# A change to a kernel

A Trainium2 kernel in Tile. Each change is traced through the code before it is run; then its result is given, and at the end why.

## The inputs

From the reference program:

~~~python
kernel_name = 'mk_gnn_resnorm_d1_gnn_r8_220b8f'
_drawn_inputs = setup_inputs
def setup_inputs(seed: int=0):
    np.random.seed(seed)
    _w = jnp.asarray
    def _rec_inputs():
        import jax
        import jax.numpy as jnp
        _gk = jax.random.key(seed)
        x = -0.0005121 + 1.001 * jax.random.normal(jax.random.fold_in(_gk, 1), (6250, 64), jnp.float32)
        _s = jax.random.randint(jax.random.fold_in(_gk, 2), (100000,), 0, 6250, jnp.int32)
        _d = jax.random.randint(jax.random.fold_in(_gk, 3), (100000,), 0, 6250, jnp.int32)
        _loop = jnp.arange(6250, dtype=jnp.int32)
        src = jnp.concatenate([_s, _d, _loop])
        dst = jnp.concatenate([_d, _s, _loop])
        _o = jnp.argsort(dst, stable=True)
        src = src[_o]
        dst = dst[_o]
        edge_attr_64 = -8.16379e-05 + 0.999858 * jax.random.normal(jax.random.fold_in(_gk, 11), (206250, 64), jnp.float32)
        return (x, src, dst, edge_attr_64)
    x, src, dst, edge_attr_64 = _rec_inputs()
    def _L0_gnn_setup():
        import jax, jax.numpy as jnp
        import numpy as np
        N = 6250
        EG = 200000
        IN = 64
        OUT = 64
        H = 4
        D = OUT // H
        key = jax.random.key(seed)
        ks = jax.random.split(key, 12)
        s = 1.0 / np.sqrt(IN)
        return {'x': jax.random.normal(ks[0], (N, IN), jnp.float32), 'edge_attr': jax.random.normal(ks[1], (EG, IN), jnp.float32), 'edge_index': jax.random.randint(ks[2], (2, EG), 0, N, jnp.int32), 'Wq': jax.random.uniform(ks[3], (OUT, IN), jnp.float32, -s, s), 'bq': jax.random.uniform(ks[4], (OUT,), jnp.float32, -s, s), 'Wk': jax.random.uniform(ks[5], (OUT, IN), jnp.float32, -s, s), 'bk': jax.random.uniform(ks[6], (OUT,), jnp.float32, -s, s), 'We': jax.random.uniform(ks[7], (OUT, IN), jnp.float32, -s, s), 'be': jax.random.uniform(ks[8], (OUT,), jnp.float32, -s, s), 'Wv': jax.random.uniform(ks[9], (OUT, IN), jnp.float32, -s, s), 'bv': jax.random.uniform(ks[10], (OUT,), jnp.float32, -s, s)}
    _L0_gnn_all = _L0_gnn_setup()
    _L0_gnn_in = {k: v for k, v in _L0_gnn_all.items() if k in ('Wq', 'bq', 'Wk', 'bk', 'We', 'be', 'Wv', 'bv')}
    del _L0_gnn_all
    return {'x': x, 'src': src, 'dst': dst, 'edge_attr_64': edge_attr_64, 'L0_gnn_Wq': _L0_gnn_in['Wq'], 'L0_gnn_bq': _L0_gnn_in['bq'], 'L0_gnn_Wk': _L0_gnn_in['Wk'], 'L0_gnn_bk': _L0_gnn_in['bk'], 'L0_gnn_We': _L0_gnn_in['We'], 'L0_gnn_be': _L0_gnn_in['be'], 'L0_gnn_Wv': _L0_gnn_in['Wv'], 'L0_gnn_bv': _L0_gnn_in['bv']}
def setup_inputs(seed=0):
    import zlib
    import numpy as np
    out = dict(_drawn_inputs(seed))
    spreads = {}
    factors = {'L0_gnn_bq': 2.919}
    for name, (base, spread) in spreads.items():
        noise = np.random.default_rng([zlib.crc32(name.encode()), seed]).standard_normal(out[name].shape)
        drawn = base * np.exp(spread * noise) if base else spread * noise
        out[name] = jnp.asarray(drawn.astype(out[name].dtype))
    for name, factor in factors.items():
        out[name] = (out[name] * factor).astype(out[name].dtype)
    return out
~~~

## The kernel

This version passes the check below. Parts that the changes do not touch are left out, as marked.

~~~python
from contextlib import ExitStack
import concourse.bass as bass
import concourse.tile as tile
from concourse import mybir
from concourse._compat import with_exitstack
F32 = mybir.dt.float32
BF16 = mybir.dt.bfloat16
I32 = mybir.dt.int32
AF = mybir.ActivationFunctionType
OP = mybir.AluOpType
AX = mybir.AxisListType
P = 128
N = 6250
C = 64
H = 4
D = C // H
E = 206250
T = -(-E // P)
G = 8
NG = -(-T // G)
STEPS = [(g, 2) for g in range(0, NG - 8, 2)] + [(g, 1) for g in range(NG - 8, NG)]
NS = len(STEPS)
NR2 = 112
ONES = NS - 8
WHOLE = NS - 2
LG = 2
RG = 16
NB = 50
NR = P * NB
RING = 8
STEP = 31
SLACK = 27
BATCHES = 16, 32, 42, 47
STORES = 16, 32, 42, 47, 48, 49
KEYS = 26 * 8
KEYBUFS = 2
W = 42
CB = 10
KVB = 5
TB = 4
PAD = N
SPARE = N + 1
TABLES = 4
BIG = N // P
REST = N - BIG * P
def tiles_of(g):
    return min(G, T - g * G)
def tiles_in(s):
    return sum(tiles_of(g) for g in groups_of(s))
def groups_of(s):
    return range(STEPS[s][0], STEPS[s][0] + STEPS[s][1])
BATCH = 4
UNITS = NB // 2
MOST = 5
LEAD = 6
XG = 5
def first_unit(g):
    return UNITS * ((g - LEAD) // 3) + (0, 9, 17)[(g - LEAD) % 3]
def when(k):
    return max(g for g in range(LEAD + 3 * k // UNITS + 3) if first_unit(g) <= k)
LAST = max(m for m in range(1, NG) if when(UNITS * m - 1) + 8 < NG)
BEGIN = [when(UNITS * m) for m in range(LAST)]
READY = [when(UNITS * m + UNITS - 1) for m in range(LAST)]
PICKED = [(READY[m] + 4, READY[m] + 5) for m in range(LAST)]
ALL_PICKED = {g for pair in PICKED for g in pair}
assert len(ALL_PICKED) == 2 * LAST and min(ALL_PICKED) > XG
assert all(BEGIN[m + 1] > BEGIN[m] + 1 for m in range(LAST - 1))
def place_of(g):
    s = max(s for s in range(NS) if STEPS[s][0] <= g)
    return s, (g - STEPS[s][0]) * G
def is_picked(g, j):
    return g in ALL_PICKED and j >= tiles_of(g) - 2
BLOCKS = (RING, 24, 4), (24, 40, READY[0] + 4), (40, BIG + 1, READY[0] + 6)
def about_where(g):
    return STEP * g + g // 32
def layer_norm(nc, pool, acc, p, b):
    mean = pool.tile([P, b], F32, name="mean")[:p]
    nc.vector.tensor_reduce(mean, acc, axis=AX.X, op=OP.add)
    nc.vector.tensor_scalar(mean, mean, 1.0 / C, None, op0=OP.mult)
    nc.vector.tensor_sub(acc, acc, mean[:, :, None].to_broadcast([p, b, C]))
    sq = pool.tile([P, b, C], F32, name="sq")[:p]
    nc.scalar.activation(sq, acc, AF.Square)
    var = pool.tile([P, b], F32, name="var")[:p]
    nc.vector.tensor_reduce(var, sq, axis=AX.X, op=OP.add)
    nc.vector.tensor_scalar(var, var, 1.0 / C, 1e-5, op0=OP.mult, op1=OP.add)
    nc.scalar.activation(var, var, AF.Sqrt)
    nc.vector.reciprocal(var, var)
    nc.vector.tensor_mul(acc, acc, var[:, :, None].to_broadcast([p, b, C]))
@with_exitstack
def tile_gnn(ctx: ExitStack, tc: tile.TileContext, x, x_blocks, by_rows, xT, wT, bias, beT, weT, eT, src, src_rows, dst,
             dst_rows, out):
    nc = tc.nc
    consts = ctx.enter_context(tc.tile_pool(name="consts", bufs=1))
    dram = ctx.enter_context(tc.tile_pool(name="dram", bufs=1, space=bass.MemoryType.DRAM))
    ctx.enter_context(tc.manual_schedule())
    x_blocks = x_blocks.rearrange("p (b c) -> p b c", c=C)
    out = out.rearrange("p (b c) -> p b c", c=C)
    kv_tab = dram.tile([NR, 2 * C], F32, name="kv_tab")
    q3_tab = dram.tile([NR, 3 * C], BF16, name="q3_tab")
    key_tab = dram.tile([NR2, 2 * G * P], BF16, name="key_tab")
    kv_v = kv_tab.rearrange("(p b) c -> p b c", p=P)
    q3_v = q3_tab.rearrange("(p b) (i c) -> p b i c", p=P, i=3)
    src_i = consts.tile([P, T], I32, name="src_i")
    dst_i = consts.tile([P, T], I32, name="dst_i")
    kvs = [consts.tile([P, 2 * G, 2 * C], F32, name=f"kv{i}") for i in range(KVB)]
    def kv_of(g):
        s = max(s for s in range(NS) if STEPS[s][0] <= g)
        j = (g - STEPS[s][0]) * G
        return kvs[s % KVB][:, j:j + G, :]
    diff = consts.tile([P, P], I32, name="diff")
    nc.gpsimd.iota(diff, pattern=[[1, P]], base=0, channel_multiplier=-1)
    row_i = consts.tile([P, 1], I32, name="row_i")
    nc.gpsimd.iota(row_i, pattern=[[0, 1]], base=0, channel_multiplier=1)
    ident = consts.tile([P, P], F32, name="ident")
    ident_b = consts.tile([P, P], BF16, name="ident_b")
    row = consts.tile([P, 1], F32, name="row")
    row3 = consts.tile([P, 1], F32, name="row3")
    from_row = consts.tile([P, 1], F32, name="from_row")
    upper = consts.tile([P, 1], F32, name="upper")
    half_b = consts.tile([P, 1], BF16, name="half_b")
    row_b = consts.tile([P, 1], BF16, name="row_b")
    minus_row3 = consts.tile([P, 1], F32, name="minus_row3")
    one_p = consts.tile([P, 1], F32, name="one_p")
    ones_b = consts.tile([3, P], BF16, name="ones_b")
    key = consts.tile([P, T, 2], BF16, name="key")
    key_i = consts.tile([P, KEYS], I32, name="key_i")
    base = consts.tile([2, NR2], I32, name="base")
    above = consts.tile([P, 7, 32], F32, name="above")
    below = consts.tile([P, 7, 32], F32, name="below")
    n_wide = consts.tile([1, 1], I32, name="n_wide")
    we_sb = consts.tile([P, 2 * C], F32, name="we_sb")
    be_p = consts.tile([3, G, C], BF16, name="be_p")
    wkv = consts.tile([P, 2, 2 * C], F32, name="wkv")
    w2 = consts.tile([P, 2 * C], F32, name="w2")
    bkv_p = consts.tile([3, BATCH, 2 * C], BF16, name="bkv_p")
    parts = consts.tile([P, NB // 2, 3, 2, C], BF16, name="parts")
    be_col = consts.tile([P, 1], F32, name="be_col")
    acc = consts.tile([P, RING, C], F32, name="acc")
    loads = ctx.enter_context(tc.tile_pool(name="loads", bufs=4))
    windows = ctx.enter_context(tc.tile_pool(name="windows", bufs=8))
    B = BIG + 1
    y = consts.tile([P, B, C], F32, name="y")
    y_flat = y.rearrange("p b c -> p (b c)")
    early = y_flat.bitcast(BF16)
    early_to = [early[:3 * W, k * G * P:(k + 1) * G * P].rearrange("p (j e) -> p j e", j=G) for k in range(4)]
    early_from = early[:, 4 * G * P:4 * G * P + BATCH * P]
    early_odd = y_flat[:, 2 * G * P + BATCH * P // 2:][:, :BATCH * P].bitcast(I32)
    ET, QW, at = {}, {}, {}
    SRC, FROM, ODD, KB, TO = ({} for _ in range(5))
    def fetch_edges(q):
        lo, hi = q * LG * G // 2, min((q + 1) * LG * G, T) // 2
        et = loads.tile([P, LG * G // 2, P], F32, name="et")
        nc.sync.dma_start(et[:, :hi - lo, :], eT[:, lo:hi, :])
        for g in range(q * LG, min((q + 1) * LG, NG)):
            ET[g] = et[:, (g % LG) * G // 2:(g % LG + 1) * G // 2, :]
    def fetch_queries(g):
        if g % RG == 0:
            for i in range(2):
                _, vs = nc.values_load_multi_w_load_instructions(
                    base[i:i + 1, g // 2:(g + RG) // 2], engines=[mybir.EngineType.SP], min_val=0,
                    max_val=N, skip_runtime_bounds_check_because="the least of some destinations")
                for k, v in enumerate(vs):
                    at[g + 2 * k + i] = v
        QW[g] = windows.tile([3 * W, C], BF16, name="qw")
        nc.sync.dma_start(QW[g], q3_tab[bass.ds(at[g], W), :].rearrange("n (i c) -> (n i) c", i=3))
    def fetch_sources(m, pool):
        if m < LAST:
            SRC[m] = pool.tile([P, BATCH * P], I32, name="srcs")
            nc.sync.dma_start(SRC[m], src_rows[m:m + 1, :].to_broadcast([P, BATCH * P]))
    def sources(m, from_, odd):
        if m < LAST:
            FROM[m], ODD[m] = from_, odd
            nc.scalar.activation(FROM[m], SRC[m], AF.Identity, bias=from_row, scale=0.5)
            nc.vector.tensor_scalar(ODD[m], SRC.pop(m), 1, None, op0=OP.bitwise_and)
    def fetch_keys(g, pool):
        kb = pool.tile([3 * W, 2 * G * P], BF16, name="kb", bufs=KEYBUFS)
        for i in range(2):
            KB[g + i] = kb[:, i * G * P:(i + 1) * G * P]
        return nc.sync.dma_start(kb, key_tab[g // 2:g // 2 + 1, :].to_broadcast([3 * W, 2 * G * P]))
    def onehot_rows(g, to):
        n = tiles_of(g)
        TO[g] = to
        nc.scalar.activation(TO[g][:, :n, :],
                             KB.pop(g)[:, :n * P].rearrange("p (j e) -> p j e", j=n),
                             AF.Square, bias=minus_row3[:3 * W])
    def onehot_rows_rest(g):
        n = tiles_of(g)
        nc.scalar.activation(TO[g][:, :n, :], TO[g][:, :n, :], AF.Relu, bias=one_p[:3 * W],
                             scale=-1.0)
    def keys(t0):
        n = min(KEYS, T - t0)
        nc.vector.tensor_scalar(key_i[:, :n], dst_i[:, t0:t0 + n], P - 1, None, op0=OP.bitwise_and)
        nc.vector.tensor_copy(key[:, t0:t0 + n], key_i[:, :n, None].to_broadcast([P, n, 2]))
    def gather_kv(g, j):
        t = g * G + j
        return nc.gpsimd.indirect_dma_start(
            out=kv_of(g)[:, j, :], out_offset=None, in_=kv_tab[:, :],
            in_offset=bass.IndirectOffsetOnAxis(ap=src_i[:, t:t + 1], axis=0))
    def lots(s):
        some = []
        for g in groups_of(s):
            js = [j for j in range(tiles_of(g)) if not is_picked(g, j)]
            some += [(g, js[:len(js) // 2]), (g, js[len(js) // 2:])]
        return some
    def alone(some):
        return [(g, [j]) for g, js in some for j in js]
    def behind(ins, other):
        tc.add_manual_dep(ins.ins, other.ins.name, mybir.DependencyInfo(
            mybir.DependencyClass.Sync, mybir.DependencyReason.DATA), reason="lots")
    def gather(lot):
        (g, js), after = lot
        for j in js:
            ins = gather_kv(g, j)
            if j == js[0]:
                behind(ins, after)
    with tc.tile_pool(name="nodes", bufs=1) as nodes, \
            tc.tile_pool(name="chunks", bufs=2) as chunks, \
            tc.tile_pool(name="npsum", bufs=4, space=bass.MemoryType.PSUM) as npsum:
        about_i = nodes.tile([NG // 2, 2], I32, name="about_i")
        nc.gpsimd.iota(about_i, pattern=[[STEP, 2]], base=0, channel_multiplier=2 * STEP)
        from_i = nodes.tile([P, 7, 32], I32, name="from_i")
        nc.gpsimd.iota(from_i, pattern=[[32 * STEP + 1, 7], [STEP, 32]], base=P - SLACK,
                       channel_multiplier=0)
        over_i = nodes.tile([P, 6], I32, name="over_i")
        nc.gpsimd.iota(over_i, pattern=[[-16, 6]], base=-16, channel_multiplier=1)
        three_i = nodes.tile([P, W], I32, name="three_i")
        nc.gpsimd.iota(three_i, pattern=[[-3, W]], base=-3, channel_multiplier=1)
        slots = [kv.rearrange("p t c -> p (t c)") for kv in kvs]
        x_nodes = slots[1][:, :30 * C], slots[3][:, :20 * C]
        src_x = nodes.tile([P, XG * G], I32, name="src_x")
        nc.scalar.dma_start(src_x, src[:, :XG * G])
        w_sb = nodes.tile([C + 1, 3 * C], F32, name="w_sb")
# ... lines 233 to 235 left out
        tab = tables.enter_context(tc.tile_pool(name="tables", bufs=1))
        xT_sb = tab.tile([C + 1, NR], F32, name="xT_sb")
        ones = tab.tile([NB - CB, P], F32, name="ones")
        ones_tab = dram.tile([NB - CB, P], F32, name="ones_tab")
        rows_i = tab.tile([NR2, 2, G * P], I32, name="rows_i")
        key_rows = tab.tile([NR2, 2, G * P], BF16, name="key_rows")
# ... lines 242 to 254 left out
        bkv_all = nodes.tile([P, 2 * C], F32, name="bkv_all")
        nc.sync.dma_start(bkv_all, bias[:, :2 * C].to_broadcast([P, 2 * C]))
        bkv_sb = nodes.tile([3, 2 * C], F32, name="bkv_sb")
        nc.sync.dma_start(bkv_sb, bias[:, :2 * C].to_broadcast([3, 2 * C]))
        be_sb = nodes.tile([3, C], F32, name="be_sb")
# ... lines 260 to 265 left out
        XS = [x_rows[:, g * G:(g + 1) * G, :] for g in range(XG - 1)]
        XS.append(nodes.tile([P, G, C], F32, name="xs"))
        first_tiles = [(g, j) for g in range(XG) for j in range(G)]
        mark = []
        def collect(g, j):
            ins = nc.gpsimd.indirect_dma_start(
                out=XS[g][:, j, :], out_offset=None, in_=x[:, :],
                in_offset=bass.IndirectOffsetOnAxis(ap=src_x[:, g * G + j:g * G + j + 1], axis=0))
            if mark:
                behind(ins, mark[-1])
        for _ in range(G):
            collect(*first_tiles.pop(0))
        about = nodes.tile([NG // 2, 2], F32, name="about")
        over = nodes.tile([P, 6], F32, name="over")
        more32 = nodes.tile([P, 1], F32, name="more32")
        three = nodes.tile([P, W], F32, name="three")
        def numbers():
            nc.vector.tensor_scalar(ident, diff, 0.0, None, op0=OP.is_equal)
            nc.vector.tensor_copy(ident_b, ident)
            nc.vector.tensor_copy(row, row_i)
        def expected():
            nc.vector.tensor_copy(about, about_i)
            nc.vector.tensor_scalar(over, over_i, -0.5, None, op0=OP.is_gt)
            nc.vector.tensor_reduce(more32, over, axis=AX.X, op=OP.add)
            nc.vector.tensor_scalar(about, about, more32[:NG // 2], None, op0=OP.add)
        def thirds_of():
            nc.vector.tensor_scalar(three, three_i, -0.5, None, op0=OP.is_gt)
            nc.vector.tensor_reduce(row3, three, axis=AX.X, op=OP.add)
            nc.vector.tensor_scalar(row3, row3, 3.0, None, op0=OP.mult)
            nc.vector.tensor_scalar(minus_row3, row3, -1.0, None, op0=OP.mult)
        def constants():
            nc.vector.tensor_scalar(from_row, row, -float(NB // 2), P + 0.75, op0=OP.mult, op1=OP.add)
            nc.vector.tensor_scalar(upper, row, C - 0.5, None, op0=OP.is_gt)
            nc.vector.tensor_copy(row_b, row_i)
            nc.vector.tensor_scalar(row_i, row_i, 1, None, op0=OP.arith_shift_right)
            nc.vector.tensor_scalar(half_b, row_i, P + 1.0, None, op0=OP.add)
            nc.vector.memset(one_p, 1.0)
            nc.vector.memset(ones_b, 1.0)
        def three_parts(out_, values, n, times):
            part = nodes.tile([3, n], BF16, name="part", bufs=2)
            mask = nodes.tile([3, 1], F32, name="mask", bufs=2)
            cut = nodes.tile([3, n], F32, name="cut", bufs=2)
            nc.vector.memset(cut, 0.0)
            for i in range(3):
                nc.vector.tensor_copy(part, values)
                nc.vector.tensor_scalar(mask, row[:3], float(i), None, op0=OP.is_equal)
                nc.vector.scalar_tensor_tensor(cut, part, mask, cut, op0=OP.mult, op1=OP.add)
                if i < 2:
                    nc.vector.tensor_sub(values, values, part)
            nc.vector.tensor_copy(out_, cut[:, None, :].to_broadcast([3, times, n]))
        def weights():
            nc.vector.tensor_scalar(wkv[:, :, :C], wkv[:, :, :C], 1.0 / D ** 0.5, None, op0=OP.mult)
            nc.vector.tensor_scalar(bkv_all[:, :C], bkv_all[:, :C], 1.0 / D ** 0.5, None, op0=OP.mult)
            nc.vector.tensor_add(w2, wkv[:, 0], wkv[:, 1])
            nc.vector.tensor_scalar(bkv_sb[:, :C], bkv_sb[:, :C], 1.0 / D ** 0.5, None, op0=OP.mult)
        most = nodes.tile([NR2, 2], F32, name="most")
        least = nodes.tile([NR2, 2], F32, name="least")
        def destinations():
            turned = npsum.tile([2, NR2], F32, name="ps")
# ... lines 325 to 328 left out
            off = nodes.tile([NG // 2, 2], F32, name="off")
            nc.vector.tensor_sub(about, least[:NG // 2], about)
            nc.vector.tensor_scalar(off, about, SLACK + 0.5, None, op0=OP.is_gt)
            nc.vector.tensor_add(most[:NG // 2], most[:NG // 2], off)
            nc.vector.tensor_scalar(off, about, -SLACK - 0.5, None, op0=OP.is_lt)
            nc.vector.tensor_add(most[:NG // 2], most[:NG // 2], off)
            wide = nodes.tile([NR2, 1], F32, name="wide")
            nc.vector.tensor_reduce(wide, most, axis=AX.X, op=OP.add)
            one = nodes.tile([NR2, 1], F32, name="one")
            nc.vector.memset(one, 1.0)
            for i in range(2):
                nc.vector.tensor_scalar(key_rows[:, i], rows_i[:, i], least[:, i:i + 1], 3.0,
                                        op0=OP.subtract, op1=OP.mult)
            return wide, one
        def masks():
            nc.vector.tensor_scalar(from_i, from_i, P - 1, None, op0=OP.bitwise_and)
            from_f = nodes.tile([P, 7, 32], F32, name="from_f")
            nc.vector.tensor_copy(from_f, from_i)
            nc.vector.tensor_scalar(above, from_f, row, None, op0=OP.is_le)
            nc.vector.tensor_scalar(below, from_f, row, None, op0=OP.is_gt)
        q3 = nodes.tile([P, NB, 3, C], BF16, name="q3")
        late = []
        def rest_of_q():
            q, two = late.pop(0)
            nc.scalar.activation(q3[:, two, 1], q, AF.Copy)
            nc.vector.tensor_sub(q3[:, two, 2], q, q3[:, two, 1])
        for i in range(NB // CB):
            bs = slice(i * CB, (i + 1) * CB)
            kv_sb = chunks.tile([P, CB, 2 * C], F32, name="kv_sb")
            for b in range(0, CB, 2):
                two = slice(i * CB + b, i * CB + b + 2)
                ps = npsum.tile([P, 2, 3 * C], F32, name="ps")
                for u in range(2):
                    c0 = (i * CB + b + u) * P
                    mark.append(nc.tensor.matmul(ps[:, u, :], xT_sb[:, c0:c0 + P], w_sb, start=True,
                                                 stop=True))
                nc.scalar.activation(kv_sb[:, b:b + 2, :], ps[:, :, :2 * C], AF.Copy)
                q = ps[:, :, 2 * C:]
                nc.scalar.activation(q3[:, two, 0], q, AF.Copy)
                nc.vector.tensor_sub(q, q, q3[:, two, 0])
                late.append((q, two))
                if len(late) > 1:
                    rest_of_q()
# ... lines 372 to 382 left out
                if place == (2, 4):
                    nc.vector.tensor_reduce(most, rows_i, axis=AX.X, op=OP.max)
                if place == (2, 8):
                    nc.vector.tensor_reduce(least, rows_i, axis=AX.X, op=OP.min)
# ... lines 387 to 413 left out
        pw = npsum.tile([1, 1], F32, name="ps")
# ... lines 415 to 418 left out
        late_pool = later.enter_context(tc.tile_pool(name="later", bufs=1))
# ... lines 420 to 428 left out
        def x_turned(g, h):
            tp = npsum.tile([P, 2, P], F32, name="tp", bufs=2)
            for u in range(2):
                j = 4 * h + 2 * u
                nc.tensor.transpose(tp[:, u, :], XS[g][:, j:j + 2, :].rearrange("p j c -> p (j c)"),
                                    ident)
            xe = nodes.tile([P, 2, P], F32, name="xe", bufs=2)
            nc.scalar.activation(xe, tp, AF.Copy)
            return xe
        def first_kv(g, h, xe):
            pv = npsum.tile([P, 4, 2 * C], F32, name="pv", bufs=2)
            for u in range(2):
                nc.tensor.matmul(pv[:, 2 * u:2 * u + 2, :], xe[:, u, :], wkv, start=True, stop=True)
            return nc.vector.tensor_add(kv_of(g)[:, 4 * h:4 * h + 4, :], pv,
                                        bkv_all[:, None, :].to_broadcast([P, 4, 2 * C]))
        def parts_of_x(i, part):
            us = slice(i * 5, (i + 1) * 5)
            xu = x_nodes[i // 3].rearrange("p (u t c) -> p u t c", t=2, c=C)[:, i % 3 * 5:][:, :5]
            if part == 2:
                nc.vector.tensor_sub(parts[:, us, 2], xu, parts[:, us, 1])
            else:
                nc.scalar.activation(parts[:, us, part], xu, AF.Copy)
                if part == 0:
                    nc.vector.tensor_sub(xu, xu, parts[:, us, 0])
# ... lines 453 to 481 left out
    def edge_values(pe, et, n):
        nc.tensor.matmul(pe[:, :n, :], ones_b, be_p[:, :n, :], start=True, stop=False,
                         skip_group_check=True)
        for u in range(n // 2):
            nc.tensor.matmul(pe[:, 2 * u:2 * u + 2, :], et[:, u, :], we_sb, start=False,
                             stop=u == n // 2 - 1, skip_group_check=True)
    rv = nc.values_load(n_wide[0:1, 0:1], min_val=0, max_val=NR2 * 4)
    with tc.If(rv == 0) as branch:
        with tc.tile_pool(name="work", bufs=2) as work, \
                tc.tile_pool(name="accp", bufs=1) as accp, \
                tc.tile_pool(name="fixed", bufs=1, space=bass.MemoryType.PSUM) as fixed, \
                tc.tile_pool(name="psum", bufs=1, space=bass.MemoryType.PSUM) as psum:
            OH, OF, EB, TERM, MSG, SCORE, HOT = ({} for _ in range(7))
            still = fixed.tile([P, 4 * P], F32, name="still")
# ... lines 496 to 500 left out
            room = fixed.tile([P, 4 * P], F32, name="room")
            pa = room[:, :3 * C]
            sum_ = room[:, 3 * C:4 * C]
            px = [fixed.tile([P, 4 * P], F32, name=f"pick{k}") for k in range(2)]
            xs = [accp.tile([P, 4 * P], F32, name=f"x{k}") for k in range(2)]
            ee = fixed.tile([P, G // 2, P], F32, name="ee")
            qq = fixed.tile([P, G // 2, P], F32, name="qq")
            qe = [fixed.tile([P, G, C], F32, name=f"qe{k}") for k in range(2)]
            def rooms_of(m):
                return px[m % 2].rearrange("p (j c) -> p j c", j=BATCH)
            def pairs(ap):
                return ap.rearrange("p (a b) -> p a b", b=2)
            def from_odd():
                return (work.tile([P, BATCH * P], BF16, name="from"),
                        work.tile([P, BATCH * P], I32, name="odd", bufs=3))
            def pieces(g):
                some, k, end = [], max(first_unit(g), 0), min(first_unit(g + 1), UNITS * LAST)
                while k < end:
                    some.append((k, min(end, k + MOST, (k // UNITS + 1) * UNITS)))
                    k = some[-1][1]
                return some
            def hots(k, end):
                m, lo, hi = k // UNITS, k % UNITS, (end - 1) % UNITS + 1
                HOT[k] = work.tile([P, MOST, BATCH * P], BF16, name="hot", bufs=5)
                shape = [P, hi - lo, BATCH * P // 2, 2]
                nc.vector.tensor_tensor(
                    HOT[k][:, :hi - lo].rearrange("p b (a c) -> p b a c", c=2),
                    pairs(FROM[m])[:, None].to_broadcast(shape),
                    block2[:, lo:hi, None, :].to_broadcast(shape), op=OP.is_equal)
            def by_two(todo):
                blocks = [(k, w, w + 1 == end) for k, end in todo for w in range(k, end)]
                return [blocks[i:i + 2] for i in range(0, len(blocks), 2)]
            def picks(todo):
                for k, w, last in todo:
                    hot = HOT.pop(k) if last else HOT[k]
                    m, u = w // UNITS, w % UNITS
                    for part in range(3):
                        product(px[m % 2], parts[:, u, part].rearrange("p t c -> p (t c)"),
                                         hot[:, w - k, :], start=u == 0 and part == 0,
                                         stop=u == UNITS - 1 and part == 2)
            def picked(m):
                nc.vector.scalar_tensor_tensor(xs[m % 2], ODD.pop(m), upper, px[m % 2], op0=OP.is_equal,
                                               op1=OP.mult)
            def picked_kv(m):
                rooms = rooms_of(m)
                product(rooms, ones_b, bkv_p, start=True, stop=False, skip_group_check=True)
                for j in range(BATCH):
                    product(rooms[:, j], xs[m % 2][:, j * P:(j + 1) * P], w2,
                                     start=False, stop=j == BATCH - 1, skip_group_check=True)
            def place_kv(m):
                for i, g in enumerate(PICKED[m]):
                    n = tiles_of(g)
                    nc.scalar.activation(kv_of(g)[:, n - 2:n, :], rooms_of(m)[:, 2 * i:2 * i + 2], AF.Copy)
            mark = []
            def product(*aps, **kw):
                mark.append(nc.tensor.matmul(*aps, **kw))
            def edges(g):
                n = tiles_of(g) // 2
                product(ee[:, :n, :], we_sb, ET[g][:, :n, :], start=True, stop=True)
            def biased(g):
                n = tiles_of(g) // 2
                EB[g] = work.tile([P, G // 2, P], F32, name="eb")
                nc.scalar.activation(EB[g][:, :n], ee[:, :n], AF.Identity, bias=be_col)
            def queries(g):
                n = tiles_of(g)
                for u in range(2):
                    product(qq[u * C:(u + 1) * C, :n // 2, :], QW[g], TO[g][:, u:n:2, :],
                                     start=True, stop=True)
            def terms(g):
                n = tiles_of(g) // 2
                TERM[g] = work.tile([P, G // 2, P], F32, name="term")
                nc.vector.tensor_mul(TERM[g][:, :n], EB.pop(g)[:, :n], qq[:, :n])
            def turn(g):
                for u in range(tiles_of(g) // 2):
                    nc.tensor.transpose(qe[g % 2][:, 2 * u:2 * u + 2, :].rearrange("p j c -> p (j c)"),
                                        TERM[g][:, u, :], ident)
            def onehot_edges(s):
                n, t0 = tiles_in(s), STEPS[s][0] * G
                if s <= ONES or (s - ONES) % 2 == 0:
                    OH[s] = work.tile([P, 2 * G, P], BF16, name="of")
                else:
                    OH[s] = OH[s - 1][:, G:]
                shape = [P, n, P // 2, 2]
                nc.vector.tensor_tensor(OH[s].rearrange("p t (a c) -> p t a c", c=2)[:, :n],
                                        pairs(col)[:, None].to_broadcast(shape),
                                        key[:, t0:t0 + n, None, :].to_broadcast(shape),
                                        op=OP.is_equal)
            def products(g):
                n = tiles_of(g)
                prod = work.tile([P, G, C], F32, name="prod", bufs=1)
                nc.vector.tensor_mul(prod[:, :n, :], kv_of(g)[:, :n, :C], qe[g % 2][:, :n, :])
                SCORE[g] = work.tile([P, G, H], F32, name="score", bufs=3)
                score = SCORE[g][:, :n]
                nc.vector.tensor_reduce(score, prod[:, :n, :].rearrange("p g (h d) -> p g h d", h=H),
                                        axis=AX.X, op=OP.add)
                nc.vector.tensor_scalar(score, score, -5.0, 5.0, op0=OP.max, op1=OP.min)
            def weigh(g):
                score = SCORE[g][:, :tiles_of(g)]
                nc.scalar.activation(score, score, AF.Exp)
            def message(g):
                s, k = place_of(g)
                n = tiles_of(g)
                if s < WHOLE:
                    if k == 0:
                        MSG[s] = work.tile([P, 2 * G, 3, C], BF16, name="msg")
                    to = qe[g % 2][:, :n, :]
                else:
                    MSG[s] = kvs[(s - 2) % KVB][:, G:, :C]
                    to = MSG[s][:, :n, :]
                nc.vector.tensor_mul(to.rearrange("p g (h d) -> p g h d", h=H),
                                     kv_of(g)[:, :n, C:].rearrange("p g (h d) -> p g h d", h=H),
                                     SCORE[g][:, :n, :, None].to_broadcast([P, n, H, D]))
            def part_of(g, i):
                s, k = place_of(g)
                n = tiles_of(g)
                return qe[g % 2][:, :n, :], MSG[s][:, k:k + n, i, :]
            def keep(g, i):
                left, part = part_of(g, i)
                nc.scalar.activation(part, left, AF.Copy)
            def take(g, i):
                left, part = part_of(g, i)
                nc.vector.tensor_sub(left if i == 0 else part_of(g, 2)[1], left, part)
            def widen(s):
                n = tiles_in(s)
                OF[s] = kvs[s % KVB][:, G:, :]
                nc.scalar.activation(OF[s][:, :n, :], OH[s][:, :n, :], AF.Copy)
            def pa_of(s):
                return {NS - 3: px[0][:, :3 * C], NS - 2: px[1][:, :C], NS - 1: ee[:, 0, :C]}.get(s, pa)
            def sums(s):
                n = tiles_in(s)
                for j in range(n):
                    product(pa_of(s), (OF if s >= WHOLE else OH)[s][:, j, :],
                            MSG[s][:, j].rearrange("p i c -> p (i c)") if s < WHOLE else MSG[s][:, j, :],
                            start=j == 0, stop=j == n - 1,
                                     skip_group_check=True)
            def slot_of(b):
                return acc[:, b, :] if b < RING else y[:, b, :]
            def mask_of(mask, s):
                g = STEPS[s][0]
                return mask[:, g // 32, g % 32:g % 32 + 1]
            def first_row(s):
                return about_where(STEPS[s][0]) - SLACK
            def add(s):
                b = first_row(s) // P
                what = pa_of(s)
                if s < WHOLE:
                    nc.vector.tensor_reduce(sum_, what.rearrange("p (i c) -> p c i", i=3), axis=AX.X,
                                            op=OP.add)
                    what = sum_
                for k, mask in ((b, above), (b + 1, below)):
                    if 0 <= k < BIG + 1:
                        slot = slot_of(k)
                        nc.vector.scalar_tensor_tensor(slot, what, mask_of(mask, s), slot,
                                                       op0=OP.mult, op1=OP.add)
            stats = accp.tile([P, B, 2], F32, name="stats")
            rstd = accp.tile([P, B], F32, name="rstd")
            due = {b: min([s for s in range(NS) if first_row(s) >= (b + 1) * P] + [NS])
                   for b in range(B)}
            assert due[B - 3] <= NS - 4 and due[B - 2] < NS and first_row(NS - 1) // P == B - 1
            assert BATCHES[-1] == B - 2
            def fetch_blocks(g):
                for lo, hi, when_ in BLOCKS:
                    if g == when_:
                        nc.sync.dma_start(y[:, lo:hi, :], x_blocks[:, lo:hi, :])
            def spreads(b):
                six = work.tile([P, 6], F32, name="six")
                nc.vector.bn_stats(six, slot_of(b))
                nc.vector.bn_aggr(stats[:, b, :], six)
            def roots(lo, hi):
                nc.vector.tensor_scalar(rstd[:, lo:hi], stats[:, lo:hi, 1], 1e-5, None, op0=OP.add)
                nc.scalar.activation(rstd[:, lo:hi], rstd[:, lo:hi], AF.Sqrt)
            def scales(lo, hi):
                nc.vector.reciprocal(rstd[:, lo:hi], rstd[:, lo:hi])
            def norm(b):
                nc.vector.tensor_scalar(y[:, b, :], slot_of(b), stats[:, b, 0:1], rstd[:, b:b + 1],
                                        op0=OP.subtract, op1=OP.mult)
                if b + 1 in STORES:
                    lo = max([0] + [k for k in STORES if k <= b])
                    nc.sync.dma_start(out[:, lo:b + 1, :], y[:, lo:b + 1, :])
            def last_add(s):
                nc.vector.scalar_tensor_tensor(y[:, B - 1, :], pa_of(s), mask_of(above, s), y[:, B - 1, :],
                                               op0=OP.mult, op1=OP.add)
            closed, scaled, normed = 0, 0, 0
            step_of = {g: s for s in range(NS) for g in groups_of(s)}
            ends = {groups_of(s)[-1]: s for s in range(NS)}
            fetch_sources(1, work)
            fetch_keys(4, work)
            fetch_edges(2)
            for g in range(2):
                edges(g)
                biased(g)
                queries(g)
                terms(g)
            turn(0)
            edges(2)
            biased(2)
            for mc in pieces(0):
                hots(*mc)
            for g in range(NG + 1):
                now, before = g < NG, g > 0
                todo, ahead = pieces(g), pieces(g + 1)
                going, where = [], []
                if g < 2:
                    going = alone(lots(4)[2 * g:2 * g + 2])
                elif now and step_of[g] + KVB - 1 < NS:
                    going = lots(step_of[g] + KVB - 1)
                    going = alone(going[:2] if g == groups_of(step_of[g])[0] else going[2:])
                if g % LG == 0 and g + 3 * LG < NG:
                    fetch_edges(g // LG + 3)
                if g + 1 in BEGIN[1:]:
                    fetch_sources(BEGIN.index(g + 1) + 1, work)
                if g + 4 < NG:
                    fetch_queries(g + 4)
                if g % 2 == 0 and g + 6 < NG:
                    fetch_keys(g + 6, work)
                done = [s for s in range(NS) if groups_of(s)[-1] + 2 == g]
                parted = now and step_of[g] < WHOLE
                fetch_blocks(g)
                if now:
                    products(g)
                    weigh(g)
                for mc in ahead[:1]:
                    hots(*mc)
                if now:
                    message(g)
                if g + 4 < NG:
                    onehot_rows(g + 4, work.tile([3 * W, G, P], BF16, name="to", bufs=4))
                if parted:
                    keep(g, 0)
                for mc in ahead[1:]:
                    hots(*mc)
                if parted:
                    take(g, 0)
                if g > groups_of(ONES - 1)[-1]:
                    for s in done:
                        add(s)
                if g - 1 in READY:
                    picked(READY.index(g - 1))
                where.append(mark[-1])
                if g + 3 < NG:
                    edges(g + 3)
                if g - 2 in READY:
                    picked_kv(READY.index(g - 2))
                    place_kv(READY.index(g - 2))
                where.append(mark[-1])
                for some in by_two(todo):
                    picks(some)
                    where.append(mark[-1])
                if g + 1 < NG:
                    turn(g + 1)
                if g + 2 < NG:
                    queries(g + 2)
                where.append(mark[-1])
                if g - 1 in ends and now:
                    sums(ends[g - 1])
                if g + 4 < NG:
                    onehot_rows_rest(g + 4)
                if parted:
                    keep(g, 1)
                if g + 3 < NG:
                    biased(g + 3)
                if g in BEGIN:
                    sources(BEGIN.index(g) + 1, *from_odd())
                for i, lot in enumerate(going):
                    gather((lot, where[i * len(where) // len(going)]))
                for h in ([g] if g < NG - 3 else []) + ([g + 1] if NG - 4 <= g < NG - 1 else []):
                    if h not in ends:
                        continue
                    s = ends[h]
                    t0 = STEPS[s][0] * G
                    for t in range(t0, t0 + tiles_in(s)):
                        if t and t % KEYS == 0:
                            keys(t)
                    onehot_edges(s)
                    if s >= WHOLE:
                        widen(s)
                if parted:
                    take(g, 1)
                if g <= groups_of(ONES - 1)[-1]:
                    for s in done:
                        add(s)
                if g + 2 < NG:
                    terms(g + 2)
                if done:
                    while closed < B - 2 and due[closed] <= done[-1] + 1:
                        spreads(closed)
                        closed += 1
                    if closed in BATCHES and closed > scaled:
                        roots(scaled, closed)
                        scales(scaled, closed)
                        scaled = closed
                    for _ in range(3):
                        if normed < scaled:
                            norm(normed)
                            normed += 1
            sums(NS - 1)
            spreads(B - 2)
            assert normed == B - 2
            roots(B - 2, B - 1)
            last_add(NS - 1)
            spreads(B - 1)
            roots(B - 1, B)
            scales(B - 2, B - 1)
            norm(B - 2)
            scales(B - 1, B)
            norm(B - 1)
    with branch.Else():
        sums = [dram.tile([NR, C], F32, name=f"sums{i}") for i in range(TABLES)]
        with tc.tile_pool(name="gconsts", bufs=1) as gc, \
                tc.tile_pool(name="gloads", bufs=3) as loads, \
                tc.tile_pool(name="ggath", bufs=3) as gath, \
                tc.tile_pool(name="gwork", bufs=1) as work, \
                tc.tile_pool(name="gpsum", bufs=2, space=bass.MemoryType.PSUM) as psum:
            zeros = gc.tile([P, CB * C], F32, name="zeros")
            nc.vector.memset(zeros, 0.0)
            for s in sums:
                for i in range(0, NB, CB):
                    nc.scalar.dma_start(s.rearrange("(p n) c -> p (n c)", p=P)[:, i * C:(i + CB) * C],
                                        zeros)
            q_tab = dram.tile([NR, C], F32, name="q_tab")
            q_sb = gc.tile([P, NB, C], F32, name="q_sb")
            parts = gc.tile([P, NB, 3, C], BF16, name="parts")
            nc.sync.dma_start(parts, q3_v)
            nc.vector.tensor_add(q_sb, parts[:, :, 1], parts[:, :, 2])
            nc.vector.tensor_add(q_sb, q_sb, parts[:, :, 0])
            nc.sync.dma_start(q_tab.rearrange("(p b) c -> p b c", p=P), q_sb)
            upto = gc.tile([P, P], F32, name="upto")
            nc.vector.tensor_scalar(upto, diff, 0.0, None, op0=OP.is_le)
            spare = gc.tile([P, 1], F32, name="spare")
            nc.vector.tensor_scalar(spare, row, float(SPARE), None, op0=OP.add)
            dst_f = gc.tile([P, T], F32, name="dst_f")
            nc.vector.tensor_copy(dst_f, dst_i)
            dst_s = gc.tile([P, T], F32, name="dst_s")
            nc.vector.tensor_scalar(dst_s, dst_f, spare, None, op0=OP.subtract)
            ET, Q, AGG, IDX = {}, {}, {}, {}
            def load(g):
                n = tiles_of(g) // 2
                ET[g] = loads.tile([P, G // 2, P], F32, name="get")
                nc.sync.dma_start(ET[g][:, :n, :], eT[:, g * G // 2:g * G // 2 + n, :])
            def gather(g, j):
                if j == 0:
                    Q[g] = gath.tile([P, G, C], F32, name="gq")
                t = g * G + j
                if g >= 2 * 4 or is_picked(g, j):
                    gather_kv(g, j)
                nc.gpsimd.indirect_dma_start(
                    out=Q[g][:, j, :], out_offset=None, in_=q_tab[:, :],
                    in_offset=bass.IndirectOffsetOnAxis(ap=dst_i[:, t:t + 1], axis=0))
            def scatter(g, j):
                nc.gpsimd.indirect_dma_start(
                    out=sums[(g * G + j) % TABLES][:, :],
                    out_offset=bass.IndirectOffsetOnAxis(ap=IDX[g][:, j:j + 1], axis=0),
                    in_=AGG[g][:, j, :], in_offset=None, compute_op=OP.add)
            def compute(g):
                n = tiles_of(g)
                t0 = g * G
                same = work.tile([P, G, P], F32, name="same")
                count = work.tile([P, G], F32, name="count")
                for b in range(n // 4):
                    pb = psum.tile([P, 4, P], F32, name="gpb")
                    for i in range(4):
                        t = t0 + 4 * b + i
                        nc.tensor.transpose(pb[:, i, :], dst_f[:, t:t + 1].to_broadcast([P, P]), ident)
                    for i in range(4):
                        j = 4 * b + i
                        nc.vector.scalar_tensor_tensor(
                            same[:, j, :], pb[:, i, :], dst_f[:, t0 + j:t0 + j + 1], upto,
                            op0=OP.is_equal, op1=OP.mult, accum_out=count[:, j:j + 1])
                rows = work.tile([P, G], F32, name="rows")
                nc.vector.scalar_tensor_tensor(rows[:, :n], count[:, :n], 1.0, dst_s[:, t0:t0 + n],
                                               op0=OP.is_equal, op1=OP.mult)
                IDX[g] = work.tile([P, G], I32, name="idx", bufs=3)
                nc.vector.tensor_scalar(IDX[g][:, :n], rows[:, :n], spare, None, op0=OP.add)
                pe = psum.tile([P, G, C], F32, name="gpe")
                edge_values(pe, ET[g], n)
                prod = work.tile([P, G, C], F32, name="gprod")
                nc.vector.tensor_mul(prod[:, :n, :], kv_of(g)[:, :n, :C], Q[g][:, :n, :])
                nc.vector.tensor_mul(prod[:, :n, :], prod[:, :n, :], pe[:, :n, :])
                score = work.tile([P, G, H], F32, name="gscore")
                nc.vector.tensor_reduce(score[:, :n, :],
                                        prod[:, :n, :].rearrange("p g (h d) -> p g h d", h=H),
                                        axis=AX.X, op=OP.add)
                nc.vector.tensor_scalar(score[:, :n, :], score[:, :n, :], -5.0, 5.0,
                                        op0=OP.max, op1=OP.min)
                nc.scalar.activation(score[:, :n, :], score[:, :n, :], AF.Exp)
                AGG[g] = work.tile([P, G, C], F32, name="agg", bufs=2)
                msg = work.tile([P, G, C], F32, name="gmsg")
# ... lines 888 to 890 left out
                pa = psum.tile([P, G, C], F32, name="gpa")
# ... lines 892 to 894 left out
            for g in range(2):
                load(g)
                for j in range(tiles_of(g)):
                    gather(g, j)
            for g in range(NG + 1):
                if g + 2 < NG:
                    load(g + 2)
                if g < NG:
                    compute(g)
                for j in range(G):
                    if g + 2 < NG and j < tiles_of(g + 2):
                        gather(g + 2, j)
                    if g and j < tiles_of(g - 1):
                        scatter(g - 1, j)
        with tc.tile_pool(name="last", bufs=1) as last:
            B = BIG + 1
            acc = last.tile([P, B, C], F32, name="gacc")
            nc.sync.dma_start(acc, x_blocks)
            for i, s in enumerate(sums):
                part = last.tile([P, B, C], F32, name="part", bufs=2)
# ... lines 915 to 919 left out
def kernel(x, src, dst, edge_attr_64, L0_gnn_Wq, L0_gnn_bq, L0_gnn_Wk, L0_gnn_bk,
# ... lines 921 to 924 left out
    def padded(a, n, value=0):
        a = np.asarray(a)
        return np.concatenate([a, np.full((n - a.shape[0], *a.shape[1:]), value, a.dtype)])
    def whole(a):
        return np.ascontiguousarray(np.asarray(a))
    x = whole(x)
    edges = padded(edge_attr_64, P * T).reshape(T // 2, 2, P, C)
    arrays = {
        "in_x": x,
# ... lines 934 to 940 left out
        "in_weT": whole(np.asarray(L0_gnn_We).T),
        "in_eT": whole(edges.transpose(1, 3, 0, 2)).reshape(P, T // 2, P),
        "in_src": whole(padded(src, P * T).reshape(T, P).T),
        "in_src_rows": padded(src, P * T).reshape(T, P)[
# ... lines 945 to 950 left out
    args = [nc.dram_tensor(n, a.shape, mybir.dt.from_np(a.dtype), kind="ExternalInput").ap()
            for n, a in arrays.items()]
    args.append(nc.dram_tensor("out", (P, (BIG + 1) * C), F32, kind="ExternalOutput").ap())
    with tile.TileContext(nc) as tc:
        tile_gnn(tc, *args)
    result = np.asarray(run_bass_kernel_spmd(nc, [arrays], core_ids=[0]).results[0]["out"])
    return whole(result.reshape(P, BIG + 1, C).transpose(1, 0, 2).reshape(P * (BIG + 1), C)[:N])
~~~

## The check

Each version is built for the chip and then run in the instruction-level simulator with its race detector on. The run must end, and the outputs must be finite and agree with the reference within bounds. A version can fail by a data race, a semaphore race, a deadlock, NaN or inf, wrong values, a read of memory that it has not written, or a refusal by the build. The simulator fills memory that was never written with NaN and refuses most reads of bytes that still belong to an earlier tile. Tile gives a tile its slot at its first write; tiles of one tag take their slots in the order in which the code first writes them, while other ready work may be reordered; a deadlock over slots is found when the kernel is built.

## Change 1, to the kernel above

~~~diff
--- before.py
+++ after.py
@@ -55,7 +55,7 @@
 LEAD = 6
 XG = 5
 def first_unit(g):
-    return UNITS * ((g - LEAD) // 3) + (0, 9, 17)[(g - LEAD) % 3]
+    return 7 * (g - LEAD)
 def when(k):
     return max(g for g in range(LEAD + 3 * k // UNITS + 3) if first_unit(g) <= k)
 LAST = max(m for m in range(1, NG) if when(UNITS * m - 1) + 8 < NG)
@@ -716,9 +716,14 @@
                 done = [s for s in range(NS) if groups_of(s)[-1] + 2 == g]
                 parted = now and step_of[g] < WHOLE
                 fetch_blocks(g)
+                where.append(mark[-1])
+                if g + 3 < NG:
+                    edges(g + 3)
                 if now:
                     products(g)
                     weigh(g)
+                if g + 3 < NG:
+                    biased(g + 3)
                 for mc in ahead[:1]:
                     hots(*mc)
                 if now:
@@ -736,9 +741,6 @@
                         add(s)
                 if g - 1 in READY:
                     picked(READY.index(g - 1))
-                where.append(mark[-1])
-                if g + 3 < NG:
-                    edges(g + 3)
                 if g - 2 in READY:
                     picked_kv(READY.index(g - 2))
                     place_kv(READY.index(g - 2))
@@ -757,8 +759,6 @@
                     onehot_rows_rest(g + 4)
                 if parted:
                     keep(g, 1)
-                if g + 3 < NG:
-                    biased(g + 3)
                 if g in BEGIN:
                     sources(BEGIN.index(g) + 1, *from_odd())
                 for i, lot in enumerate(going):
~~~

### Trace

1. The hunks in order.
 - `first_unit(g)` becomes `7 * (g - LEAD)`. This feeds `when`, `LAST`, `BEGIN`, `READY`, `PICKED`, `BLOCKS` and `pieces`, and through them tags `hot`, `from`, `odd`, `srcs` and PSUM `pick0`/`pick1`.
 - `edges(g + 3)` and its `where` entry move to the head of the trip, writing PSUM `ee`.
 - `biased(g + 3)` moves behind `weigh(g)`, writing tag `eb` (2 slots) from `ee`.
 - The old places of both are deleted.

2. Sizes: T = 1612, NG = 202, UNITS = 25. The old rate was 25 units per 3 trips (8.33 per trip); the new one is 7 per trip.

3. `when(k)` searches `range(LEAD + 3 * k // UNITS + 3)`, so its result is at most 8 + 3k//25. The true trip is 6 + k//7. Do these agree? At k = 24: 9 against a limit of 10. At k = 49: 13 and 13. At k = 74: 16 and 16. At k = 99: true trip 20, limit 19. From there `when` answers too early, and the gap grows.

4. Do the asserts catch it? READY = 9, 13, 16, 19, 22, ... (10 + 3m from m = 3). PICKED pairs are 13/14, 17/18, 20/21, 23/24: all distinct and above XG. BEGIN = 6, 9, 13, 16, 20, 23, 26, 29, 32, 35: every gap is at least 3. LAST: 7 + 3m + 8 < 202 gives 62. The asserts on `ALL_PICKED` and `BEGIN` hold.

5. `hot` has 5 slots. A trip's 7 units split into 2 pieces, or 3 when a batch boundary falls after 1 or 6 of them. Neighbouring trips cannot both hold a boundary, so todo plus ahead is at most 5. That suspicion closes.

6. Does `picked(3)` see finished sums? READY[3] = 19, so it runs at trip 20 ahead of `picks(todo)`. `pieces(20)` holds (98, 100), units 23 and 24 of batch 3, so `px[1]` still lacks two blocks. K and V of sources in those blocks would come out wrong for picked tiles. Later batches lose more: `pieces(201)` ends at 1372 of 1550. On a chip this would be a wrong-values fault, if the program ever ran.

7. Tag `from` comes from `work`, 2 slots. FROM[m+2] takes the slot of FROM[m], and its write is in `sources`, at trip BEGIN[m+1]. The last reader of FROM[m] is `hots`, one trip before its unit is picked. Passing-range check, m = 1: last unit 49 is picked at 13, hot at 12; FROM[3] is written at BEGIN[2] = 13, after it. Good.

8. m = 7: last unit 199 is picked at 34, hot at 33; FROM[9] is written at BEGIN[8] = 32. The write now precedes the last reader of the slot's old tile. A vector-only path to `hots` at 33 may still exist: it sits behind `products(33)` but ahead of `message(33)`.

9. m = 8: last unit 224 is picked at 38, hot at 37; FROM[10] is written by ScalarE at BEGIN[9] = 35. ScalarE is strict FIFO by the Trainium skill's TensorE page, and `manual_schedule()` is in force. So `weigh(36)` stands behind the blocked `nc.scalar.activation(FROM[m], ...)`. On VectorE, `message(36)` needs `weigh(36)` and stands before `hots` of trip 37. That `hots` is the access FROM[8] must finish before its slot is free. The circle is FROM[10] → hots(224) → message(36) → weigh(36) → FROM[10].

10. Could moving ready work dissolve it? The lag grows without limit. Near trip 190 the units picked belong to m = 52, while batches near 60 are being finished. Picks into `px` follow `picked_kv` of those later batches, which need ODD and hence SRC. SRC has only the work pool's 2 slots, each freed by a FROM write that needs older FROM slots. Those slots wait for `hots` of m about 53, which need `hot` slots freed by the same picks. A circle remains through data and slots even without the order of step 9.

11. The `edges`/`biased` move. At the head of trip g, EB[g+2] is live until `terms(g + 2)` at the end, and EB[g+3] takes the other slot, since EB[g+1] was consumed in trip g-1. Two slots suffice. `ee` is read by `biased(g + 3)` before `edges(g + 4)` rewrites it. `ET[g+3]` was fetched trips earlier. At g = 0 `mark` is filled by the prologue, so `mark[-1]` exists. At the end `sums(NS - 1)` uses `ee` after the last `biased`. The move closes.

12. Weighing: the reordering is sound. The unit schedule and the bounded search in `when` part ways from unit 99. The early read of step 6 needs a run to show, while the slot circle of steps 9 and 10 is met when the kernel is built. The forecast is a deadlock over the `from` slots, with the early read of step 6 as the fault behind it.

Verdict before the run: it deadlocks (chance of passing: 3 in 100).

### Result

The version deadlocked.

~~~text
DeadlockException: Deadlock detected!
Tile from_4021 (needed by I-4023, InstActivation from kernel.py::173) is waiting for a slot of tag 'from' (without tag= or offset=, a tile's tag is its name) of pool 'work' (bufs=2); all of that tag's slots are held by from_3480, from_3765.
Tile et_4237 (needed by I-4238, InstDMACopy from kernel.py::153) is waiting for a slot of tag 'et' (without tag= or offset=, a tile's tag is its name) of pool 'loads' (bufs=4); all of that tag's slots are held by et_3878, et_4060, et_601, et_603.
If the tiles on a line above must be live at the same time, raise bufs= for their tag or give some of them another tag.
  line 954, in kernel: with tile.TileContext(nc) as tc:
~~~

## Trying a fix

Steps 3 and 9 found it: `when` stops at 8 + 3k//25, short of 6 + k//7, so `sources` writes FROM too early. That is `from_4021`, needed by I-4023, facing `from_3480` and `from_3765` in 2 slots; `et_4237` likely stalls behind the same circle.

~~~diff
--- before.py
+++ after.py
@@ -58,5 +58,5 @@
     return 7 * (g - LEAD)
 def when(k):
-    return max(g for g in range(LEAD + 3 * k // UNITS + 3) if first_unit(g) <= k)
+    return max(g for g in range(LEAD + k // 7 + 1) if first_unit(g) <= k)
 LAST = max(m for m in range(1, NG) if when(UNITS * m - 1) + 8 < NG)
 BEGIN = [when(UNITS * m) for m in range(LAST)]
~~~

`when(k)` becomes exactly 6 + k//7. Every batch's last `hots` then precedes the `sources` call that reuses its FROM slot, and `picked` follows its last product. LAST falls to 52, READY still ends at 191, BEGIN gaps stay 3 or 4, and `hot` needs at most 5 slots. Both asserts hold. The remaining risk is the left-out host selection for `in_src_rows`, which likely follows PICKED. Chance of passing: 88 in 100.

The patched version passed the check.

The run confirms that the one line cures the fault for the check; the patched version was not run on a chip. The rate and the `edges`/`biased` move stay, with no order added. Given up: ten batches of picked tiles, 40 tiles now gathered. "READY still ends at 191" holds against the original kernel; the failing version ended at 193. The remark on `in_src_rows` guesses at left-out lines.

## Why change 1 failed

A slot passes to its next tile after the old tile's last reader, and under `tc.manual_schedule()` engine order still stands: a write that waits holds back what its engine does next. The message shows the slot wait; that the order stands is read from `tc.manual_schedule()` in the code. Before the change the search bound matched 25 units per 3 trips, so each `from` slot was rewritten after its last `hots`.

On a chip. The build stops while the instructions are being ordered, so no program exists and nothing reaches a chip.

The trace in hindsight. Steps 3, 8 and 9 decided it, from the capped search to the circle; the message confirms the tag.

Step 3 says of k = 99 "From there `when` answers too early"; k = 100 and k = 125 still come out right, at 20 and 23. Nor is 99 the first unit that goes wrong, as step 12 has it: k = 91 already gives 18 where the trip is 19. Among the first and last units of batches, which are all that `BEGIN` and `READY` ask for, 99 is the first.

Step 10 says units near trip 190 "belong to m = 52"; trip 190 itself picks 1288 to 1294, batch 51, and batch 52 begins with unit 1300 at trip 191. The circle of step 9 does not need that step.

The second fault, `picked(3)` at trip 20 before units 98 and 99, was not run. The patched version lacks it: READY[3] becomes 20, so `picked(3)` comes at trip 21. That version keeps the `edges`/`biased` move and passes, so the move is settled for the check.

To carry over. When a change alters the rate of a schedule function, recompute any search bound in its inverse for later batches as well as the first few, then compare each slot's rewrite trip with the last reader's trip and the engine order between them.
